# A change to a kernel

A Trainium2 kernel in Tile. Each change is traced through the code before it is run; then its result is given, and at the end why.

## The inputs

From the reference program:

~~~python
kernel_name = 'mk_seq_postln_d1_jaxref_r4_f3922a'
_drawn_inputs = setup_inputs
def setup_inputs(seed: int=0):
    np.random.seed(seed)
    _w = jnp.asarray
    def _L0_attn_setup():
        import jax, jax.numpy as jnp
        import numpy as np
        B, SEQ, EMBED, HEADS = (1, 1024, 1024, 16)
        HEAD_DIM = EMBED // HEADS
        ROT = 64
        MASKED_BIAS = -1000000000.0
        def _rotate_every_two(x):
            x1 = x[..., ::2]
            x2 = x[..., 1::2]
            return jnp.stack((-x2, x1), axis=-1).reshape(x.shape)
        def _apply_rope(x, sin, cos):
            sin = jnp.repeat(sin, 2, axis=-1)[None, :, None, :]
            cos = jnp.repeat(cos, 2, axis=-1)[None, :, None, :]
            return x * cos + _rotate_every_two(x) * sin
        key = jax.random.key(seed)
        ks = jax.random.split(key, 5)
        s = 0.02
        return {'hidden_states': jax.random.normal(ks[0], (B, SEQ, EMBED), jnp.float32), 'w_q': jax.random.normal(ks[1], (EMBED, EMBED), jnp.float32) * s, 'w_k': jax.random.normal(ks[2], (EMBED, EMBED), jnp.float32) * s, 'w_v': jax.random.normal(ks[3], (EMBED, EMBED), jnp.float32) * s, 'w_out': jax.random.normal(ks[4], (EMBED, EMBED), jnp.float32) * s}
    _L0_attn_in = _L0_attn_setup()
    def _L0_ffn_setup():
        import jax, jax.numpy as jnp
        import numpy as np
        key = jax.random.key(seed)
        k1, k2, k3 = jax.random.split(key, 3)
        B, S, D_in, D_out = (4, 512, 1024, 1024)
        x = jax.random.normal(k1, (B, S, D_in), dtype=jnp.float32)
        weight = jax.random.randint(k2, (D_out, D_in), -32, 32, dtype=jnp.int32).astype(jnp.int8)
        scales = (jax.random.uniform(k3, (D_out,), dtype=jnp.float32) * 0.002 + 0.0005).astype(jnp.float16)
        return {'x': x, 'weight': weight, 'scales': scales}
    _L0_ffn_in = _L0_ffn_setup()
    _d = {'L0_attn_hidden_states': _L0_attn_in['hidden_states'], 'L0_attn_w_q': _L0_attn_in['w_q'], 'L0_attn_w_k': _L0_attn_in['w_k'], 'L0_attn_w_v': _L0_attn_in['w_v'], 'L0_attn_w_out': _L0_attn_in['w_out'], 'L0_ffn_weight': _L0_ffn_in['weight'], 'L0_ffn_scales': _L0_ffn_in['scales']}
    _x0 = _d['L0_attn_hidden_states']
    _d['L0_attn_hidden_states'] = jax.random.normal(jax.random.fold_in(jax.random.key(seed), 1), (4, 512, 1024), dtype=_x0.dtype)
    del _x0
    return _d
def setup_inputs(seed=0):
    import zlib
    import numpy as np
    out = dict(_drawn_inputs(seed))
    spreads = {}
    factors = {}
    for name, (base, spread) in spreads.items():
        noise = np.random.default_rng([zlib.crc32(name.encode()), seed]).standard_normal(out[name].shape)
        drawn = base * np.exp(spread * noise) if base else spread * noise
        out[name] = jnp.asarray(drawn.astype(out[name].dtype))
    for name, factor in factors.items():
        out[name] = (out[name] * factor).astype(out[name].dtype)
    return out
~~~

## The kernel

This version passes the check below.

~~~python
from contextlib import ExitStack
import concourse.bass as bass
import concourse.tile as tile
from concourse import mybir
from concourse.bass import ts
from concourse.masks import make_identity
from concourse._compat import with_exitstack
FP = mybir.dt.float32
FR = mybir.dt.float32r
HP = mybir.dt.float16
I8 = mybir.dt.int8
I32 = mybir.dt.int32
AF = mybir.ActivationFunctionType
ALU = mybir.AluOpType
AX = mybir.AxisListType
P = 128
B, S, E, H, D = 4, 512, 1024, 16, 64
NC = E // P
NHP = H // 2
NI = S // P
EPS = 1e-5
SCALE = 0.125
MASKED = -1.0e9 * SCALE
KEPT = 3.4028234e38
ORDER = (1, 6, 2, 5, 3, 7, 4)
WEIGHT = {1: "A11", 2: "A12", 3: "S4", 4: "A22", 5: "S1", 6: "S2", 7: "S3"}
RIGHT = {1: "B11", 2: "B21", 3: "B22", 4: "T4", 5: "T1", 6: "T2", 7: "T3"}
X12 = 2.0**-12
LESS = 1.0 - 2.0**-13
NT = 3 * NC
@with_exitstack
def attention_ffn_kernel(
    ctx: ExitStack,
    tc: tile.TileContext,
    xT: bass.AP,
    x: bass.AP,
    wq: bass.AP,
    wk: bass.AP,
    wv: bass.AP,
    wo: bass.AP,
    w8: bass.AP,
    scales: bass.AP,
    cos: bass.AP,
    sin: bass.AP,
    out: bass.AP,
):
    nc = tc.nc
    PSUM = bass.MemoryType.PSUM
    RIGHT_SIDE = "right"
    ADD, SUB, MUL = ALU.add, ALU.subtract, ALU.mult
    const = ctx.enter_context(tc.tile_pool(name="const", bufs=1))
    ao = [tc.dram_tile([P, NHP, S], FP, name=f"ao_{b}") for b in range(B)]
    wo_s = [tc.dram_tile([P, 4, 512], FP, name=f"wos_{c}") for c in range(4)]
    def quarter(t, k, n):
        return t[:, 4 * k : 4 * k + 4, 256 * n : 256 * n + 256]
    def right_sums(R, which=(1, 2, 3, 4)):
        for n in which:
            a0, a1 = (("B12", "B11"), ("B22", "T1"), ("B22", "B12"), ("B21", "T2"))[n - 1]
            a0, a1 = R[a0], R[a1]
            if n == 3:
                R["T3"] = R["B12"]
            nc.vector.tensor_tensor(R[f"T{n}"], a0, a1, SUB)
    pjp = ctx.enter_context(tc.tile_pool(name="pj", bufs=2, space=PSUM))
    pds = ExitStack()
    pdp = pds.enter_context(tc.tile_pool(name="pd", bufs=3, space=PSUM))
    ident = const.tile([P, P], FP, name="ident")
    mask = const.tile([P, P], FP, name="mask")
    cos_sb = const.tile([P, 2, S], FP, name="cos_sb")
    sin_sb = const.tile([P, 2, S], FP, name="sin_sb")
    eps_sb = const.tile([P, 1], FP, name="eps_sb")
    warm = pjp.tile([P, 512], FP, tag="pj", name="warm")
    nc.vector.memset(sin_sb[:, 0, :], 0.0)
    nc.tensor.matmul(warm, lhsT=sin_sb[:, 0, :P], rhs=sin_sb[:, 0, :], start=True, stop=True)
    make_identity(nc, ident)
    nc.gpsimd.memset(mask, KEPT)
    nc.gpsimd.affine_select(
        out=mask,
        in_=mask,
        pattern=[[-1, P]],
        compare_op=ALU.is_ge,
        fill=MASKED,
        base=0,
        channel_multiplier=1,
    )
    nc.gpsimd.memset(eps_sb, EPS)
    NG = B * NI // 2
    rows = [(b * NI + i, b * NI + i + NI // 2) for b in range(B) for i in range(NI // 2)]
    x_sb, Bs, O = {}, {}, {}
    lo_o, hi_o = slice(0, 512), slice(512, E)
    oprod = {}
    def out_tiles():
        pool = ctx.enter_context(tc.tile_pool(name="out", bufs=1, side=RIGHT_SIDE))
        for name, kb in (
            ("ao0", 16), ("T1", 4), ("T2", 4), ("T4", 4), ("A11", 8), ("S2", 8), ("x0", 4),
            ("A12", 8), ("x1", 4),
            ("S1", 8), ("u", 2), ("v", 2),
            ("w", 2), ("sc", 2), ("words", 8),
            ("S4", 8), ("S3", 8), ("A22", 8), ("ao1", 16), ("x2", 4), ("x3", 4),
        ):
            O[name] = pool.tile([P, kb * 256], FP, name=f"o_{name}")
    def blocks(name, n):
        return O[name].rearrange("p (c o) -> p c o", c=n)
    def load_ao(b):
        t = blocks(f"ao{b % 2}", NC)
        for h in range(2):
            nc.sync.dma_start(out=t[:, 4 * h : 4 * h + 4, :], in_=ao[b][:, 4 * h : 4 * h + 4, :])
        R = {f"B{k + 1}{n + 1}": quarter(t, k, n) for k in range(2) for n in range(2)}
        for n in (1, 2, 4):
            R[f"T{n}"] = blocks(f"T{n}", 4)
        Bs[b] = R
    def load_x(g):
        for n, t in enumerate(rows[g]):
            x_sb[t] = O[f"x{(2 * g + n) % 4}"]
            nc.sync.dma_start(out=x_sb[t], in_=x[ts(t, P), :])
    def load_wo(*names):
        for n in names:
            if n[0] == "A":
                a, e = int(n[1]) - 1, int(n[2]) - 1
                nc.sync.dma_start(out=blocks(n, 4), in_=wo[:, 4 * e : 4 * e + 4, ts(a, 512)])
            else:
                for c in range(4):
                    nc.sync.dma_start(out=blocks(n, 4)[:, c, :], in_=wo_s[c][:, int(n[1]) - 1, :])
    def out_product(g, p, c, pool, tag):
        b, i = divmod(g, NI // 2)
        first = {2: 1}.get(p, p)
        if first == p and c == 0:
            oprod[g, p] = pool.tile([P, 512], FP, tag=tag, name=f"y_{g}_{p}")
        ps = oprod[g, first]
        nc.tensor.matmul(
            ps,
            lhsT=Bs[b][RIGHT[p]][:, c, ts(i, P)],
            rhs=blocks(WEIGHT[p], 4)[:, c, :],
            start=(first == p and c == 0),
            stop=(c == 3),
            skip_group_check=True,
        )
        if c < 3:
            return
        xa, xb = (x_sb[t] for t in rows[g])
        if p == 1:
            nc.scalar.copy(O["u"], ps)
        elif p == 2:
            nc.vector.tensor_add(xa[:, lo_o], ps, xa[:, lo_o])
        elif p == 6:
            nc.vector.tensor_add(O["u"], ps, O["u"])
        elif p == 5:
            nc.vector.tensor_add(O["v"], ps, O["u"])
            nc.gpsimd.tensor_add(xb[:, lo_o], O["v"], xb[:, lo_o])
            nc.gpsimd.tensor_add(xb[:, hi_o], O["v"], xb[:, hi_o])
        elif p == 3:
            nc.vector.tensor_add(xb[:, lo_o], ps, xb[:, lo_o])
        elif p == 7:
            nc.vector.tensor_add(O["w"], ps, O["u"])
            nc.vector.tensor_add(xb[:, hi_o], ps, xb[:, hi_o])
            nc.gpsimd.tensor_add(xa[:, hi_o], O["w"], xa[:, hi_o])
            norm(xb, f"a{rows[g][1]}")
        elif p == 4:
            nc.vector.tensor_add(xa[:, hi_o], ps, xa[:, hi_o])
            norm(xa, f"a{rows[g][0]}")
    stp = ctx.enter_context(tc.tile_pool(name="st2", bufs=4))
    def norm(r, name, stats=None):
        if stats is None:
            stats = stp.tile([P, 2, 6], FP, tag="stats", name=f"stats_{name}")
            for n in range(2):
                nc.vector.bn_stats(stats[:, n, :], r[:, ts(n, 512)])
        mv = stp.tile([P, 2], FP, tag="mv", name=f"mv_{name}")
        nc.vector.bn_aggr(mv, stats)
        rstd = stp.tile([P, 1], FP, tag="rstd", name=f"rstd_{name}")
        nc.scalar.activation(rstd, mv[:, 1:2], AF.Sqrt, bias=eps_sb)
        nc.vector.reciprocal(rstd, rstd)
        nc.vector.tensor_scalar(r, r, mv[:, 0:1], rstd, ALU.subtract, ALU.mult)
    swap = [p ^ 1 for p in range(32)]
    GROUPS = [((0, 0), (1, P)), ((2, 0),), ((3, 0),)]
    WIDE = (3 * P, 3 * P, 4 * P)
    NB = 13
    with tc.tile_pool(name="raw", bufs=2) as rawp, tc.tile_pool(name="qk", bufs=2) as qkp, tc.tile_pool(
        name="stage", bufs=3
    ) as stagep, ExitStack() as heads, ExitStack() as at_digits:
        digitp = at_digits.enter_context(tc.tile_pool(name="digits", bufs=1, side=RIGHT_SIDE))
        units = [(2 * h + b, hp) for h in range(B // 2) for hp in range(NHP) for b in range(2)]
        NU = len(units)
        qk, prod, va, plan = {}, {}, {}, {}
        XD, WD = [], []
        for b in range(2):
            XD.append([digitp.tile([P, NC, S], FR, name=f"x_{b}_{n}") for n in "hld"])
            for k in range(0 if b else 3):
                WD.append([digitp.tile([P, NC, P], FR, name=f"w_{k}_{n}") for n in "hld"])
        staged = {}
        def later(u, slot, f):
            plan.setdefault((u, slot), []).append(f)
        def run(u, slot):
            for f in plan.pop((u, slot), []):
                f()
        def stage(name, shape):
            return stagep.tile(shape, FP, tag="stage", name=name)
        def load_x2(b, n, t=None):
            cs = slice(2 * n, 2 * n + 2)
            if t is None:
                t = stage(f"sx_{b}_{n}", [P, 2, S])
                nc.sync.dma_start(out=t, in_=xT[b, :, cs, :])
            staged[b, n] = t
            nc.scalar.activation(XD[b % 2][0][:, cs, :], t, AF.Copy, scale=LESS)
        def low_x(b, n):
            h, l, d = (t[:, 2 * n : 2 * n + 2, :] for t in XD[b % 2])
            nc.vector.tensor_tensor(l, staged.pop((b, n)), h, SUB)
        def diff_x(b, n):
            h, l, d = (t[:, 2 * n : 2 * n + 2, :] for t in XD[b % 2])
            nc.vector.scalar_tensor_tensor(d, l, -1.0 / X12, h, op0=MUL, op1=ADD)
        def load_w(k, hp, raw=None):
            t = stage(f"sw_{k}_{hp}", [P, NC, P])
            if raw is None:
                nc.sync.dma_start(out=t, in_=(wq, wk, wv)[k][hp])
                raw = t
            nc.scalar.activation(WD[k][0], raw, AF.Copy, scale=LESS)
            nc.scalar.activation(t, raw, AF.Copy, scale=1.0 / X12)
            staged["w", k] = t
        def low_w(k):
            h, l, d = WD[k]
            nc.vector.scalar_tensor_tensor(l, h, -1.0 / X12, staged.pop(("w", k)), op0=MUL, op1=ADD)
        def diff_w(k):
            h, l, d = WD[k]
            nc.vector.tensor_tensor(d, h, l, SUB)
        def split_w(k):
            low_w(k)
            diff_w(k)
        def rope(u, k):
            raw = prod.pop((u, k))
            rot = rawp.tile([P, S], FP, tag="rot", name=f"rot_{u}_{k}", bufs=1)
            if k == 0:
                qk[u] = qkp.tile([P, 2, S], FP, tag="qk", name=f"qk_{u}")
            nc.vector.stream_shuffle(rot, raw, swap)
            nc.vector.tensor_mul(rot, rot, sin_sb[:, k, :])
            nc.vector.tensor_mul(raw, raw, cos_sb[:, k, :])
            nc.vector.tensor_add(qk[u][:, k, :], raw, rot)
        def raw_tile(u, k):
            tag = "v" if k == 2 else "raw"
            t = prod[u, k] = rawp.tile([P, S], FP, tag=tag, name=f"{tag}_{u}_{k}", bufs=1 if k == 2 else 2)
            return t
        def whole_product(u, k):
            b, hp = units[u]
            ps = pjp.tile([P, S], FP, tag="pj", name=f"pw_{u}_{k}")
            for c in range(NC):
                nc.tensor.matmul(
                    ps, lhsT=raw_w[:, k, c, :], rhs=raw_x[:, c, :], start=(c == 0), stop=(c == NC - 1)
                )
            nc.scalar.copy(raw_tile(u, k), ps)
        def product(u, k, n):
            b, hp = units[u]
            w, r = WD[k], XD[b % 2]
            if n in (0, 2 * NC):
                prod["A" if n == 0 else "D"] = pjp.tile([P, S], FP, tag="pj", name=f"p_{u}_{k}_{n}")
            ps = prod["A" if n < 2 * NC else "D"]
            c, part = (n // 2, n % 2) if n < 2 * NC else (n - 2 * NC, 2)
            nc.tensor.matmul(
                ps,
                lhsT=w[part][:, c, :],
                rhs=r[part][:, c, :],
                start=n in (0, 2 * NC),
                stop=n in (2 * NC - 1, NT - 1),
            )
            more = u % 2 and u + 1 < NU
            if n == 2 * NC - 1:
                prod["tA"] = rawp.tile([P, S], FP, tag="tA", name=f"tA_{u}_{k}")
                nc.scalar.activation(prod["tA"], ps, AF.Copy, scale=1.0 + X12)
            if n == NT - 1:
                nc.vector.scalar_tensor_tensor(raw_tile(u, k), ps, -X12, prod["tA"], op0=MUL, op1=ADD)
                if k < 2:
                    later(u - 1, "mid", lambda: rope(u, k))
                if more:
                    load_w(k, units[u + 1][1])
                    at_u, slot = ((u - 1, "first"), (u - 1, "late"), (u, "early"))[k]
                    if k == 2 and units[u + 1][0] == 2:
                        at_u, slot = u - 1, "late"
                    later(at_u, slot, lambda: split_w(k))
                if k == 2 and u + 2 < NU and units[u + 2][0] != b:
                    new_sequence(u, units[u + 2][0])
                if (u, k) == (NU - 1, 2):
                    at_digits.close()
                    out_tiles()
                    load_ao(0)
                    load_wo("A11", "S2")
                    load_x(0)
                    load_wo("A12", "S1", "S4", "S3", "A22")
                    load_x(1)
                    right_sums(Bs[0])
        def new_sequence(u, b):
            load_x2(b, 0)
            def late():
                low_x(b, 0)
                load_x2(b, 1)
                load_x2(b, 2)
                low_x(b, 1)
                load_x2(b, 3)
            def early():
                low_x(b, 2)
                low_x(b, 3)
            later(u - 1, "late", late)
            later(u, "early", early)
            later(u, "first", lambda: (diff_x(b, 0), diff_x(b, 1)))
            later(u, "late", lambda: (diff_x(b, 2), diff_x(b, 3)))
        OUT_SUMS = (11, 17, 19, 21, 23, 25, 27, 29)
        def out_weight_sums(n):
            c, half = divmod(n, 2)
            w = stage(f"so_{n}", [P, 4, 256])
            for a in range(2):
                for e in range(2):
                    o = a * 512 + half * 256
                    nc.sync.dma_start(out=w[:, 2 * a + e, :], in_=wo[:, 4 * e + c, o : o + 256])
            def sums():
                r = stage(f"ro_{n}", [P, 4, 256])
                for m, a0, a1, op in (
                    (0, w[:, 2], w[:, 3], ADD),
                    (1, r[:, 0], w[:, 0], SUB),
                    (2, w[:, 0], w[:, 2], SUB),
                    (3, w[:, 1], r[:, 1], SUB),
                ):
                    nc.vector.tensor_tensor(r[:, m], a0, a1, op)
                nc.sync.dma_start(out=wo_s[c][:, :, half * 256 : half * 256 + 256], in_=r)
            return sums
        def tickets():
            for u in range(1, NU):
                for k in range(3):
                    for n in range(NT):
                        yield 512, lambda u=u, k=k, n=n: product(u, k, n)
            for p in ORDER:
                for c in range(4):
                    yield 2048, lambda p=p, c=c: out_product(0, p, c, pjp, "pj")
        stream = tickets()
        def take(n):
            columns = n * 512
            while columns > 0:
                n, f = next(stream, (None, None))
                if n is None:
                    return
                f()
                columns -= n
        probs, prT, stats, s_ps = {}, {}, {}, {}
        def scores(u):
            nmx = st1.tile([P, 2 * NI], FP, tag="nmx", name=f"nmx_{u}")
            den = st1.tile([P, 2 * NI], FP, tag="den", name=f"den_{u}")
            rden = st1.tile([P, 2 * NI], FP, tag="rden", name=f"rden_{u}")
            stats[u] = nmx, den, rden
            t = qk.pop(u)
            for g, blocks in enumerate(GROUPS):
                ps = pdp.tile([P, 2, 512], FP, tag="d", name=f"s_{u}_{g}")
                s_ps[u, g] = ps
                for i, at in blocks:
                    n = (i + 1) * P
                    for j in range(2):
                        rows = slice(j * D, (j + 1) * D)
                        nc.tensor.matmul(
                            ps[:, j, at : at + n],
                            lhsT=t[rows, 0, ts(i, P)],
                            rhs=t[rows, 1, :n],
                            start=True,
                            stop=True,
                        )
        def maxima(u, g):
            nmx, den, rden = stats[u]
            ps = s_ps[u, g]
            for i, at in GROUPS[g]:
                diag = ps[:, :, at + i * P : at + (i + 1) * P]
                nc.vector.tensor_tensor(diag, diag, mask.unsqueeze(1).to_broadcast([P, 2, P]), ALU.min)
            for i, at in GROUPS[g]:
                n = (i + 1) * P
                nc.vector.tensor_reduce(
                    nmx[:, 2 * i : 2 * i + 2], ps[:, :, at : at + n], AX.X, ALU.max, negate=True
                )
        def softmax(u, g):
            nmx, den, rden = stats[u]
            ps = s_ps.pop((u, g))
            blocks = GROUPS[g]
            pr = prp.tile([P, 2, WIDE[g]], FP, tag=f"pr{g}", name=f"pr_{u}_{g}")
            probs[u, g] = pr
            for i, at in blocks:
                n = (i + 1) * P
                for j in range(2):
                    m = 2 * i + j
                    nc.scalar.activation(
                        pr[:, j, at : at + n],
                        ps[:, j, at : at + n],
                        AF.Exp,
                        bias=nmx[:, m : m + 1],
                        accum_out=den[:, m : m + 1],
                    )
            i0, i1 = blocks[0][0], blocks[-1][0] + 1
            nc.vector.reciprocal(rden[:, 2 * i0 : 2 * i1], den[:, 2 * i0 : 2 * i1])
            for i, at in blocks:
                n = (i + 1) * P
                for j in range(2):
                    m = 2 * i + j
                    p = pr[:, j, at : at + n]
                    nc.gpsimd.tensor_scalar(p, p, rden[:, m : m + 1], 1.0, ALU.mult, ALU.mult)
        def transposes(u, g):
            if g == 0:
                prT[u] = prTp.tile([P, 2, NB, P], FP, tag="prT", name=f"prT_{u}")
            pr = probs.pop((u, g))
            ps = pdp.tile([P, 2, 4, P], FP, tag="d", name=f"t_{u}_{g}")
            for j in range(2):
                for i, at in GROUPS[g]:
                    for kb in range(at // P, at // P + i + 1):
                        nc.tensor.transpose(ps[:, j, kb, :], pr[:, j, ts(kb, P)], ident)
            for i, at in GROUPS[g]:
                nc.scalar.copy(prT[u][:, :, 3 * i : 4 * i + 1, :], ps[:, :, at // P : at // P + i + 1, :])
        def turn_values(u):
            t = prod.pop((u, 2))
            ps = pdp.tile([P, 2, 4, P], FP, tag="d", name=f"vt_{u}")[:, 0]
            for kb in range(NI):
                nc.tensor.transpose(ps[:, kb, :], t[:, ts(kb, P)], ident)
            va[u] = vap.tile([P, NI, P], FP, tag="va", name=f"va_{u}")
            nc.scalar.copy(va[u], ps)
        def attend(u):
            b, hp = units[u]
            ps = pdp.tile([P, 2, 512], FP, tag="d", name=f"o_{u}")[:, 0, :]
            t, v = prT.pop(u), va.pop(u)
            for kb in range(NI):
                for j in range(2):
                    nc.tensor.matmul(
                        ps[j * D : (j + 1) * D, kb * P :],
                        lhsT=v[:, kb, j * D : (j + 1) * D],
                        rhs=t[:, j, 4 * kb : 3 * (NI - 1) + kb + 1 : 3, :],
                        start=(kb == 0),
                        stop=(kb == NI - 1),
                    )
            o = otp.tile([P, S], FP, tag="ot", name=f"ot_{u}")
            nc.scalar.copy(o, ps)
            nc.scalar.dma_start(out=ao[b][:, hp, :], in_=o)
        with tc.manual_schedule(engines={mybir.EngineType.PE, mybir.EngineType.DVE}):
            with tc.tile_pool(name="first", bufs=1) as firstp:
                raw_w = firstp.tile([P, 3, NC, P], FP, name="raw_w")
                raw_x = firstp.tile([P, NC, S], FP, name="raw_x")
                nc.sync.dma_start(out=raw_w[:, 0], in_=wq[0])
                for n in range(NC // 2):
                    nc.sync.dma_start(out=raw_x[:, 2 * n : 2 * n + 2, :], in_=xT[0, :, 2 * n : 2 * n + 2, :])
                    if n < 2:
                        nc.sync.dma_start(out=raw_w[:, n + 1], in_=(wk, wv)[n][0])
                nc.sync.dma_start(out=cos_sb, in_=cos)
                nc.sync.dma_start(out=sin_sb, in_=sin)
                for k in range(3):
                    load_w(k, 0, raw_w[:, k])
                    low_w(k)
                for n in range(NC // 2):
                    load_x2(0, n, raw_x[:, 2 * n : 2 * n + 2, :])
                    low_x(0, n)
                whole_product(0, 0)
                for n in range(2):
                    load_x2(1, n)
                rope(0, 0)
                for n in range(2):
                    low_x(1, n)
                    load_x2(1, n + 2)
                    diff_x(1, n)
                whole_product(0, 1)
                for n in range(2, 4):
                    low_x(1, n)
                diff_w(0)
                whole_product(0, 2)
                rope(0, 1)
                for n in range(2, 4):
                    diff_x(1, n)
            prp, prTp, st1, otp, vap = (
                heads.enter_context(tc.tile_pool(name=name, bufs=bufs))
                for name, bufs in (("pr", 1), ("prT", 1), ("st", 3), ("ot", 2), ("va", 2))
            )
            take(NT)
            turn_values(0)
            diff_w(1)
            later(0, "early", lambda: diff_w(2))
            later(0, "mid", lambda: (diff_x(0, 0), diff_x(0, 1)))
            later(0, "late", lambda: (diff_x(0, 2), diff_x(0, 3)))
            for u in range(NU):
                if u:
                    attend(u - 1)
                scores(u)
                run(u, "early")
                if u in OUT_SUMS:
                    later(u, "late", out_weight_sums(OUT_SUMS.index(u)))
                for g in range(3):
                    maxima(u, g)
                softmax(u, 0)
                softmax(u, 1)
                take(17)
                softmax(u, 2)
                take(9)
                transposes(u, 0)
                run(u, "first")
                run(u, "mid")
                take(10)
                transposes(u, 1)
                take(12)
                transposes(u, 2)
                run(u, "late")
                take(12)
                if u + 1 < NU:
                    turn_values(u + 1)
                take(12)
            attend(NU - 1)
            take(4 * 28)
    pds.close()
    with tc.tile_pool(name="rf", bufs=1) as rfp, tc.tile_pool(name="w8", bufs=1) as w8p, tc.tile_pool(name="row", bufs=2) as rowp, tc.tile_pool(
        name="ps_x", bufs=2, space=PSUM
    ) as ps_x, tc.tile_pool(name="ps_f", bufs=2, space=PSUM) as ps_f:
        words = O["words"]
        nc.sync.dma_start(out=words.bitcast(I32), in_=w8)
        w8_sb = words.bitcast(I8).rearrange("p (c o) -> p c o", c=NC)
        sc_sb = O["sc"].bitcast(HP)
        nc.sync.dma_start(out=sc_sb, in_=scales.partition_broadcast(P))
        sc32 = words[:, :E]
        wfv = w8p.tile([P, NC, E], FR, name="wf")
        for c in range(NC):
            nc.vector.tensor_copy(wfv[:, c, :], w8_sb[:, c, :])
        nc.gpsimd.tensor_copy(sc32, sc_sb)
        r_flat = rfp.tile([P, 4 * E], FP, name="r_flat")
        x1T = {}
        def transpose_x1(t):
            hi = rowp.tile([P, NC, P], FR, tag="x1hi", name=f"x1hi_{t}")
            lo = rowp.tile([P, NC, P], FR, tag="x1lo", name=f"x1lo_{t}")
            x1T[t] = hi, lo
            for n in range(2):
                ps = ps_x.tile([P, 4, P], FP, tag="xT", name=f"xT_{t}_{n}")
                for c in range(4):
                    nc.tensor.transpose(ps[:, c, :], x_sb[t][:, ts(4 * n + c, P)], ident)
                cs = slice(4 * n, 4 * n + 4)
                nc.scalar.copy(hi[:, cs, :], ps)
                nc.vector.tensor_tensor(lo[:, cs, :], ps, hi[:, cs, :], ALU.subtract)
        def ffn(t, last=False):
            hi, lo = x1T.pop(t)
            r = r_flat[:, ts(t % 4, E)]
            x1 = x_sb.pop(t)
            stats = stp.tile([P, 2, 6], FP, tag="stats", name=f"stats_f{t}")
            for n in range(2):
                o = ts(n, 512)
                ps = ps_f.tile([P, 512], FP, tag="f", name=f"f_{t}_{n}")
                for c in range(NC):
                    for part in (hi, lo):
                        nc.tensor.matmul(
                            ps,
                            lhsT=part[:, c, :],
                            rhs=wfv[:, c, o],
                            start=(c == 0 and part is hi),
                            stop=(c == NC - 1 and part is lo),
                        )
                nc.vector.tensor_mul(r[:, o], ps, sc32[:, o])
                (nc.vector if last else nc.gpsimd).tensor_add(r[:, o], r[:, o], x1[:, o])
                nc.vector.bn_stats(stats[:, n, :], r[:, o])
            norm(r, f"f{t}", stats)
            (nc.sync if last else nc.gpsimd).dma_start(out=out[ts(t, P), :], in_=r)
        def part(g, ps):
            if g < NG:
                for p in ps:
                    for c in range(4):
                        out_product(g, p, c, pjp, "pj")
        with tc.manual_schedule(engines={mybir.EngineType.PE}):
            for g in range(NG):
                ta, tb = rows[g]
                if g % 2 == 0 and g // 2 + 1 < B:
                    load_ao(g // 2 + 1)
                if g:
                    ffn(rows[g - 1][0])
                    if g + 1 < NG:
                        load_x(g + 1)
                part(g + 1, (1, 6))
                transpose_x1(tb)
                part(g + 1, (2,))
                if g == NG - 1:
                    transpose_x1(ta)
                ffn(tb)
                part(g + 1, (5,))
                if g < NG - 1:
                    transpose_x1(ta)
                part(g + 1, (3, 7, 4))
                if g % 2 == 0 and g // 2 + 1 < B:
                    right_sums(Bs[g // 2 + 1])
            ffn(rows[NG - 1][0], last=True)
def kernel(
    L0_attn_hidden_states, L0_attn_w_q, L0_attn_w_k, L0_attn_w_v, L0_attn_w_out, L0_ffn_weight, L0_ffn_scales
):
    import numpy as np
    import concourse.bacc as bacc
    from concourse.bass_utils import run_bass_kernel_spmd
    def pairs(w):
        w = np.asarray(w).reshape(NHP, P, NC, P)
        return np.ascontiguousarray(w.transpose(0, 3, 2, 1))
    def rows(w):
        w = np.asarray(w).reshape(E, NC, P)
        return np.ascontiguousarray(w.transpose(2, 1, 0))
    x = np.asarray(L0_attn_hidden_states)
    inv_freq = np.float32(1.0) / np.float32(10000.0) ** (np.arange(0, D, 2, dtype=np.float32) / np.float32(D))
    angle = (np.arange(S, dtype=np.float32)[:, None] * inv_freq[None, :]).astype(np.float32)
    angle = np.tile(np.repeat(angle.T, 2, axis=0), (2, 1))
    sign = np.where(np.arange(P) % 2 == 0, -1.0, 1.0).astype(np.float32)[:, None]
    scale = np.array([SCALE, 1.0], dtype=np.float32)[None, :, None]
    arrays = {
        "xT": np.ascontiguousarray(x.reshape(B, S, NC, P).transpose(0, 3, 2, 1)),
        "x": np.ascontiguousarray(x.reshape(B * S, E)),
        "wq": pairs(L0_attn_w_q),
        "wk": pairs(L0_attn_w_k),
        "wv": pairs(L0_attn_w_v),
        "wo": rows(L0_attn_w_out),
        "w8": rows(L0_ffn_weight).reshape(P, NC * E).view(np.int32),
        "scales": np.ascontiguousarray(np.asarray(L0_ffn_scales).reshape(1, E)),
        "cos": np.ascontiguousarray(np.cos(angle)[:, None, :] * scale),
        "sin": np.ascontiguousarray((np.sin(angle) * sign)[:, None, :] * scale),
    }
    nc = bacc.Bacc("TRN2", target_bir_lowering=False, num_devices=1)
    args = [
        nc.dram_tensor(f"in_{name}", a.shape, mybir.dt.from_np(a.dtype), kind="ExternalInput").ap()
        for name, a in arrays.items()
    ]
    args.append(nc.dram_tensor("out_0", (B * S, E), FP, kind="ExternalOutput").ap())
    with tile.TileContext(nc) as tc:
        attention_ffn_kernel(tc, *args)
    r = run_bass_kernel_spmd(nc, [{f"in_{k}": a for k, a in arrays.items()}], core_ids=[0])
    return np.asarray(r.results[0]["out_0"]).reshape(B, S, E)
~~~

## The check

Each version is built for the chip and then run in the instruction-level simulator with its race detector on. The run must end, and the outputs must be finite and agree with the reference within bounds. A version can fail by a data race, a semaphore race, a deadlock, NaN or inf, wrong values, a read of memory that it has not written, or a refusal by the build. The simulator fills memory that was never written with NaN and refuses most reads of bytes that still belong to an earlier tile. Tile gives a tile its slot at its first write; tiles of one tag take their slots in the order in which the code first writes them, while other ready work may be reordered; a deadlock over slots is found when the kernel is built.

## Change 1, to the kernel above

~~~diff
--- before.py
+++ after.py
@@ -89,15 +89,17 @@
     lo_o, hi_o = slice(0, 512), slice(512, E)
     oprod = {}
     def out_tiles():
-        pool = ctx.enter_context(tc.tile_pool(name="out", bufs=1, side=RIGHT_SIDE))
-        for name, kb in (
-            ("ao0", 16), ("T1", 4), ("T2", 4), ("T4", 4), ("A11", 8), ("S2", 8), ("x0", 4),
-            ("A12", 8), ("x1", 4),
-            ("S1", 8), ("u", 2), ("v", 2),
-            ("w", 2), ("sc", 2), ("words", 8),
-            ("S4", 8), ("S3", 8), ("A22", 8), ("ao1", 16), ("x2", 4), ("x3", 4),
-        ):
-            O[name] = pool.tile([P, kb * 256], FP, name=f"o_{name}")
+        places = (
+            (("S4", 8), ("S3", 8), ("A22", 8), ("ao1", 16), ("x2", 4), ("x3", 4)),
+            (("w", 2), ("sc", 2), ("words", 8)),
+            (("S1", 8), ("u", 2), ("v", 2)),
+            (("A12", 8), ("x1", 4)),
+            (("ao0", 16), ("T1", 4), ("T2", 4), ("T4", 4), ("A11", 8), ("S2", 8), ("x0", 4)),
+        )
+        for n, place in enumerate(places):
+            pool = ctx.enter_context(tc.tile_pool(name=f"out{n}", bufs=1, side=RIGHT_SIDE))
+            for name, kb in place:
+                O[name] = pool.tile([P, kb * 256], FP, name=f"o_{name}")
     def blocks(name, n):
         return O[name].rearrange("p (c o) -> p c o", c=n)
     def load_ao(b):
@@ -176,15 +178,16 @@
     with tc.tile_pool(name="raw", bufs=2) as rawp, tc.tile_pool(name="qk", bufs=2) as qkp, tc.tile_pool(
         name="stage", bufs=3
     ) as stagep, ExitStack() as heads, ExitStack() as at_digits:
-        digitp = at_digits.enter_context(tc.tile_pool(name="digits", bufs=1, side=RIGHT_SIDE))
         units = [(2 * h + b, hp) for h in range(B // 2) for hp in range(NHP) for b in range(2)]
         NU = len(units)
         qk, prod, va, plan = {}, {}, {}, {}
-        XD, WD = [], []
-        for b in range(2):
-            XD.append([digitp.tile([P, NC, S], FR, name=f"x_{b}_{n}") for n in "hld"])
-            for k in range(0 if b else 3):
-                WD.append([digitp.tile([P, NC, P], FR, name=f"w_{k}_{n}") for n in "hld"])
+        def digits(name, width):
+            pool = at_digits.enter_context(tc.tile_pool(name=name, bufs=1, side=RIGHT_SIDE))
+            return [pool.tile([P, NC, width], FR, name=f"{name}_{n}") for n in "hld"]
+        X1 = digits("x1", S)
+        WD = [digits(f"w{k}", P) for k in (2, 1, 0)][::-1]
+        XD = [digits("x0", S), X1]
+        BUSY = (NU // 2 - 2, NU // 2 - 1)
         staged = {}
         def later(u, slot, f):
             plan.setdefault((u, slot), []).append(f)
@@ -211,12 +214,14 @@
             if raw is None:
                 nc.sync.dma_start(out=t, in_=(wq, wk, wv)[k][hp])
                 raw = t
+            staged["w", k] = t, raw
+        def high_w(k):
+            t, raw = staged["w", k]
             nc.scalar.activation(WD[k][0], raw, AF.Copy, scale=LESS)
             nc.scalar.activation(t, raw, AF.Copy, scale=1.0 / X12)
-            staged["w", k] = t
         def low_w(k):
             h, l, d = WD[k]
-            nc.vector.scalar_tensor_tensor(l, h, -1.0 / X12, staged.pop(("w", k)), op0=MUL, op1=ADD)
+            nc.vector.scalar_tensor_tensor(l, h, -1.0 / X12, staged.pop(("w", k))[0], op0=MUL, op1=ADD)
         def diff_w(k):
             h, l, d = WD[k]
             nc.vector.tensor_tensor(d, h, l, SUB)
@@ -259,21 +264,28 @@
                 stop=n in (2 * NC - 1, NT - 1),
             )
             more = u % 2 and u + 1 < NU
+            if more and n == 0:
+                load_w(k, units[u + 1][1])
+            x_next = k == 2 and u + 2 < NU and units[u + 2][0] != b
+            if x_next and n == 0:
+                new_sequence(u, units[u + 2][0])
             if n == 2 * NC - 1:
                 prod["tA"] = rawp.tile([P, S], FP, tag="tA", name=f"tA_{u}_{k}")
                 nc.scalar.activation(prod["tA"], ps, AF.Copy, scale=1.0 + X12)
+                if more and k == 1:
+                    later(u - 1, "first", lambda: high_w(k))
+                elif more:
+                    high_w(k)
+                if more:
+                    if units[u + 1][0] != b - 1:
+                        late = ((u - 2, "end"), (u - 1, "late"), (u, "after"))[k]
+                    else:
+                        late = ((u - 2, "end"), (u - 1, "late"), (u - 1, "late"))[k]
+                    later(*late, lambda: split_w(k))
             if n == NT - 1:
                 nc.vector.scalar_tensor_tensor(raw_tile(u, k), ps, -X12, prod["tA"], op0=MUL, op1=ADD)
                 if k < 2:
-                    later(u - 1, "mid", lambda: rope(u, k))
-                if more:
-                    load_w(k, units[u + 1][1])
-                    at_u, slot = ((u - 1, "first"), (u - 1, "late"), (u, "early"))[k]
-                    if k == 2 and units[u + 1][0] == 2:
-                        at_u, slot = u - 1, "late"
-                    later(at_u, slot, lambda: split_w(k))
-                if k == 2 and u + 2 < NU and units[u + 2][0] != b:
-                    new_sequence(u, units[u + 2][0])
+                    later(u - 1, "late" if u - 1 in BUSY else "mid", lambda: rope(u, k))
                 if (u, k) == (NU - 1, 2):
                     at_digits.close()
                     out_tiles()
@@ -284,20 +296,27 @@
                     load_x(1)
                     right_sums(Bs[0])
         def new_sequence(u, b):
-            load_x2(b, 0)
-            def late():
-                low_x(b, 0)
-                load_x2(b, 1)
-                load_x2(b, 2)
-                low_x(b, 1)
-                load_x2(b, 3)
-            def early():
-                low_x(b, 2)
-                low_x(b, 3)
-            later(u - 1, "late", late)
-            later(u, "early", early)
-            later(u, "first", lambda: (diff_x(b, 0), diff_x(b, 1)))
-            later(u, "late", lambda: (diff_x(b, 2), diff_x(b, 3)))
+            early = 3 - b % 2
+            for n in range(early):
+                load_x2(b, n)
+            def lows(here, then):
+                def f():
+                    for n in here:
+                        low_x(b, n)
+                    for n in then:
+                        load_x2(b, n)
+                return f
+            if b % 2 == 0:
+                later(u - 1, "late", lows((0,), (3,)))
+                later(u - 1, "late", lows((1, 2), ()))
+                later(u, "first", lows((3,), ()))
+                later(u, "first", lambda: [diff_x(b, n) for n in range(3)])
+                later(u, "late", lambda: diff_x(b, 3))
+            else:
+                later(u - 1, "end", lows((0,), (2, 3)))
+                later(u, "first", lows((1, 2, 3), ()))
+                later(u, "first", lambda: [diff_x(b, n) for n in range(2)])
+                later(u, "late", lambda: [diff_x(b, n) for n in range(2, 4)])
         OUT_SUMS = (11, 17, 19, 21, 23, 25, 27, 29)
         def out_weight_sums(n):
             c, half = divmod(n, 2)
@@ -429,15 +448,17 @@
             with tc.tile_pool(name="first", bufs=1) as firstp:
                 raw_w = firstp.tile([P, 3, NC, P], FP, name="raw_w")
                 raw_x = firstp.tile([P, NC, S], FP, name="raw_x")
-                nc.sync.dma_start(out=raw_w[:, 0], in_=wq[0])
-                for n in range(NC // 2):
-                    nc.sync.dma_start(out=raw_x[:, 2 * n : 2 * n + 2, :], in_=xT[0, :, 2 * n : 2 * n + 2, :])
-                    if n < 2:
-                        nc.sync.dma_start(out=raw_w[:, n + 1], in_=(wk, wv)[n][0])
+                for c in range(0, NC, 2):
+                    nc.sync.dma_start(out=raw_w[:, 0, c : c + 2, :], in_=wq[0, :, c : c + 2, :])
+                    for n in range(c, c + 2):
+                        nc.scalar.dma_start(out=raw_x[:, n, :], in_=xT[0, :, n, :])
+                nc.sync.dma_start(out=raw_w[:, 1], in_=wk[0])
+                nc.sync.dma_start(out=raw_w[:, 2], in_=wv[0])
                 nc.sync.dma_start(out=cos_sb, in_=cos)
                 nc.sync.dma_start(out=sin_sb, in_=sin)
                 for k in range(3):
                     load_w(k, 0, raw_w[:, k])
+                    high_w(k)
                     low_w(k)
                 for n in range(NC // 2):
                     load_x2(0, n, raw_x[:, 2 * n : 2 * n + 2, :])
@@ -463,6 +484,7 @@
                 for name, bufs in (("pr", 1), ("prT", 1), ("st", 3), ("ot", 2), ("va", 2))
             )
             take(NT)
+            run(-1, "end")
             turn_values(0)
             diff_w(1)
             later(0, "early", lambda: diff_w(2))
@@ -481,6 +503,7 @@
                 softmax(u, 1)
                 take(17)
                 softmax(u, 2)
+                run(u, "after")
                 take(9)
                 transposes(u, 0)
                 run(u, "first")
@@ -494,6 +517,7 @@
                 if u + 1 < NU:
                     turn_values(u + 1)
                 take(12)
+                run(u, "end")
             attend(NU - 1)
             take(4 * 28)
     pds.close()
~~~

### Trace

1. The diff, hunk by hunk.
- `out_tiles`: one right-side pool "out" becomes five, `out0` to `out4`.
- The digit tiles move from one pool to five: `x1`, `w2`, `w1`, `w0`, `x0`. `BUSY = (14, 15)` is new.
- `load_w` keeps only the DMA. `high_w` takes the two ACT writes.
- `product`: `load_w` and `new_sequence` move to n == 0, `high_w` comes at n == 15, and the slots of `split_w` and `rope` change.
- `new_sequence` is rewritten; it loads two or three chunk pairs at once.
- The prologue DMAs are split over the sync and scalar queues, with a `high_w(k)` call added.
- New run points: `run(-1, "end")`, `run(u, "after")`, `run(u, "end")`.

2. Space of the pools. Place sizes in KiB per partition are 48 (8+8+8+16+4+4), 12, 12, 12 and 48 (16+4+4+4+8+8+4). The digit pools are x1 3·16 = 48, each w 3·4 = 12, and x0 48. The sums match place for place, 132 KiB in all, so nothing grows. `at_digits.close()` comes before `out_tiles()`, and every name read from `O` is still created.

3. Prologue. `raw_w[:, 0]` is filled by four DMAs of two chunks, and `raw_x` by eight DMAs of one chunk each, n = 0..7. All bytes are covered before `high_w(0)` and the first `load_x2`. `xT[0, :, n, :]` is [P, S], the same as `raw_x[:, n, :]`. `load_w(k, 0, raw)` stages `(t, raw)`, `high_w` writes h and t, and `low_w` reads element `[0]`, which is t. Whole and complete.

4. The ticket timetable. Each iteration u takes 17+9+10+12+12+12 = 72 tickets, and `take(NT)` has already used 24. Iteration u therefore issues:
- take 17: (u+1, k=1, n=0..16)
- take 9: (u+1, 1, 17..23), then (u+1, 2, 0..1)
- take 10: (u+1, 2, 2..11)
- take 12: (u+1, 2, 12..23), then `run(u, "late")`
- the last two takes: (u+2, 0, 0..23), then "end".

5. Are the weight digits overwritten while still read? For odd v, k = 0: `high_w(0)` comes after n = 15, and n = 16..23 read only d. `split_w(0)` runs at (v-2, "end"), after n = 23; for v = 1 that is `run(-1, "end")`. For k = 1, h is written at (v-1, "first") and the split is at (v-1, "late"), while (v+1, 1) starts in iteration v. For k = 2, the split is at (v-1, "late"), or at (v, "after") for v = 15, just ahead of take 9, which starts (v+1, 2). All are in order.

6. Are x digits overwritten while still read? `x_next` holds for u = 14 (units[16] is sequence 2) and u = 15 (units[17] is sequence 3). At product(14, 2, 0), in take 9 of iteration 13, `new_sequence(14, 2)` calls `load_x2(2, n)` for n = 0, 1, 2. `load_x2` itself issues `nc.scalar.activation(XD[b % 2][0][:, cs, :], t, AF.Copy, scale=LESS)`. This rewrites h chunks 0..5 of XD[0]. The products (14, 2, 2), (14, 2, 4), ..., (14, 2, 10) come later in the code and read `r[0][:, c, :]` for c = 1..5. They receive sequence 2's high digits beside sequence 0's low and difference digits. The values of sequence 0, head pair 7, are then wrong by order one. That is a value fault, if the program can be scheduled at all.

7. Stage slots, tag "stage", 3 slots. Iteration 13, take 9: sx_2_0, sx_2_1 and sx_2_2 take all three. (13, "late") runs low_x(2,0), load sx_2_3, then low_x(2,1) and low_x(2,2). DVE can proceed, because product (14, 2) needs only the three activations already granted. Then `load_w(0)` takes a slot and frees it at (13, "end"). sx_2_3 stays live until `low_x(2, 3)` at (14, "first").

8. Iteration 14. Take 17 issues `load_w(1)`, so sw_1 is live beside sx_2_3. Take 9 reaches product(15, 2, 0): `load_w(2)` makes sw_2 the third live tile. Then `new_sequence(15, 3)` has `early = 3 - 1 = 2` and asks for sx_3_0 and sx_3_1.
- sx_3_0 gets the slot of sx_2_3, after `low_x(2, 3)` at "first".
- sx_3_1 needs sw_1, sw_2 or sx_3_0 to be freed. sw_1 is last read by `split_w(1)` at (14, "late"), sw_2 by `split_w(2)` at (15, "after"), sx_3_0 by `low_x(3, 0)` at (14, "end").

9. Does anything before (14, "late") need sx_3_1? The activation of `load_x2(3, 1)` writes XD[1][0] chunks 2 and 3. Product (15, 2, 4), in take 10, reads chunk 2 and follows that write in the code, so it waits for it. PE is under `manual_schedule`, so products 5..23 wait too. Product (15, 2, 23) has the DVE instruction `scalar_tensor_tensor(raw_tile(u, k), ps, -X12, ...)`, issued before `run(14, "late")`. DVE is also in manual order, so `low_w(1)` stands behind it. The cycle is: low_w(1) → DVE eviction of (15, 2) → PE matmul (15, 2, 4) → ACT write of h → slot for sx_3_1 → low_w(1). ACT's freedom to reorder does not open it, since no slot can be freed elsewhere.

10. Could an out-sum tile alter this? `OUT_SUMS` has 11 and 17, none in 13 or 14. The moved `rope(15, 0)` and `rope(15, 1)` at (14, "late") are behind the same point. For rope(14, k), u - 1 = 13 is not in `BUSY`, so it stays at "mid". The "raw" tag has 2 buffers and both tiles of unit 15 fit once unit 14's are read. No relief.

11. Weighing. Two faults come from `if x_next and n == 0`. The overwritten h digits would give finite wrong values, but only in a run. The slot cycle in iteration 14 involves two engines held to code order and three occupied slots, and it is met while the kernel is built. The forecast is a deadlock over the stage slots, with wrong values as the alternative if the builder schedules around it.

Verdict before the run: it deadlocks (chance of passing: 3 in 100).

### Result

The version deadlocked.

~~~text
DeadlockException: Deadlock detected!
Tile sx_3_1_3229 (needed by I-3230, InstDMACopy from kernel.py::203) is waiting for a slot of tag 'stage' of pool 'stage' (bufs=3); all of that tag's slots are held by sw_1_0_3186, sw_2_0_3224, sx_3_0_3226.
If the tiles on a line above must be live at the same time, raise bufs= for their tag or give some of them another tag.
  line 635, in kernel: with tile.TileContext(nc) as tc:
~~~

## Trying a fix

Steps 6, 8 and 9 found both faults. `sx_3_1_3229` waits behind `sw_1_0_3186`, `sw_2_0_3224` and `sx_3_0_3226`. Starting `new_sequence` after product n == 15, the last reader of high digits, removes the overwrite and the matmuls' wait for `sx_3_1`; more slots would leave wrong values.

~~~diff
--- before.py
+++ after.py
@@ -268,6 +268,4 @@
                 load_w(k, units[u + 1][1])
             x_next = k == 2 and u + 2 < NU and units[u + 2][0] != b
-            if x_next and n == 0:
-                new_sequence(u, units[u + 2][0])
             if n == 2 * NC - 1:
                 prod["tA"] = rawp.tile([P, S], FP, tag="tA", name=f"tA_{u}_{k}")
@@ -283,4 +281,6 @@
                         late = ((u - 2, "end"), (u - 1, "late"), (u - 1, "late"))[k]
                     later(*late, lambda: split_w(k))
+                if x_next:
+                    new_sequence(u, units[u + 2][0])
             if n == NT - 1:
                 nc.vector.scalar_tensor_tensor(raw_tile(u, k), ps, -X12, prod["tA"], op0=MUL, op1=ADD)
~~~

Products 16 to 23 read only difference digits, so the eviction of (15, 2) and then `low_w(1)` can run with `sx_3_1` still waiting. Afterwards `sx_3_2` takes the slot of `sx_3_0`, and `sx_3_3` that of `sw_2` at (15, "after"). Both calls still precede (13, "late") and (14, "late"). The 132 KiB of digits stays. The remaining risk is a fault in the moved ropes or the split pools that the deadlock hid. Chance of passing: 88 in 100.

The patched version passed the check.

The run confirms that the build completes and the outputs pass; the patched version was not run on a chip. The patch cures the fault. It gives up the start of the x DMAs at n == 0; moving only the activations of `load_x2` behind n == 15 would be another place, which was not run. "n == 15, the last reader of high digits" is false: `n % 2` makes it n == 14. "More slots would leave wrong values" was not run.

## Why change 1 failed

The deciding rule, code order on both engines, is the code's `manual_schedule`; Tile adds that a tile's slot comes free only after its last access. Before the change `new_sequence` stood under `n == NT - 1` and asked for one stage tile, so no matmul of the product that called it followed its high-digit write.

The second fault's rule is that a read gets what the last earlier write in the code left. Tile keeps that order and cannot know which sequence's digits were meant. The old place under `n == NT - 1` protected this too.

On a chip. The build stops while the instructions are being ordered, so no program exists and nothing reaches a chip.

The trace in hindsight. Steps 8 and 9 decided it: they name the tile that waits, all three holders and the closed path through PE and DVE. The path itself is not in the message, but each link of it follows from the printed code.

Step 6 found a second fault, and by the printed code the overwrite is real. The patched version removes it together with the cycle. Whether its values would fall outside the bounds of the check is open; the "order one" of step 6 was never computed.

To carry over. When loads into a shared-tag pool are moved earlier, list the live tiles at each new request and find the last access of each; if they hold all of the tag's slots and every one stands behind, in an engine's fixed code order, work that needs the requested tile, the build deadlocks. Check too that what each load feeds does not overwrite data that later instructions still read.
